# Expert phase: token tiles loaded by a plain DMA and transposed on the tensor engine through PSUM, with the copies out shared by the scalar and vector engines

A Trainium2 kernel in raw Bass, reviewed for correctness before it was run.

## The reference

~~~python
import numpy as np
import jax
import jax.numpy as jnp
def _softmax(x, axis=-1):
    return jax.nn.softmax(x, axis=axis)
def _gelu(x):
    return jax.nn.gelu(x, approximate=True)
def _silu(x):
    return jax.nn.silu(x)
def _sigmoid(x):
    return jax.nn.sigmoid(x)
def _layernorm(x, axis=-1, eps=1e-05):
    m = jnp.mean(x, axis=axis, keepdims=True)
    v = jnp.var(x, axis=axis, keepdims=True)
    return (x - m) / jnp.sqrt(v + eps)
def _scatter_add(tgt, idx, src, axis=0):
    return tgt.at[idx].add(src)
def _segment_sum(src, seg, n):
    return jax.ops.segment_sum(src, seg, n)
kernel_name = 'mk_seq_preln_d1_jaxref_r4_775e1c'
def setup_inputs(seed: int=0):
    np.random.seed(seed)
    _w = jnp.asarray
    def _L0_attn_setup():
        import jax, jax.numpy as jnp
        import numpy as np
        MAX_W, MIN_W = (120, 24)
        key = jax.random.key(seed)
        ks = jax.random.split(key, 11)
        B, S, D, H = (2, 512, 256, 16)
        hd = D // H
        s = 1.0 / float(np.sqrt(D))
        return {'x': jax.random.normal(ks[0], (B, S, D), jnp.float32), 'alpha': jnp.float32(0.1), 'Wq': jax.random.normal(ks[1], (D, D), jnp.float32) * s, 'bq': jnp.zeros((D,), jnp.float32), 'Wk': jax.random.normal(ks[2], (D, D), jnp.float32) * s, 'bk': jnp.zeros((D,), jnp.float32), 'Wv': jax.random.normal(ks[3], (D, D), jnp.float32) * s, 'bv': jnp.zeros((D,), jnp.float32), 'W_o': jax.random.normal(ks[4], (H, hd, hd), jnp.float32), 'Wfc': jax.random.normal(ks[5], (D, D), jnp.float32) * s, 'bfc': jnp.zeros((D,), jnp.float32)}
    _L0_attn_in = _L0_attn_setup()
    def _L0_ffn_setup():
        import jax, jax.numpy as jnp
        import numpy as np
        DIM = 256
        HID = 512
        OUT = 256
        NE = 8
        TOPK = 2
        def _xavier(key, shape):
            fan_in, fan_out = (shape[-2], shape[-1])
            lim = jnp.sqrt(6.0 / (fan_in + fan_out))
            return jax.random.uniform(key, shape, jnp.float32, -lim, lim)
        key = jax.random.key(seed)
        ks = jax.random.split(key, 8)
        X = jax.random.normal(ks[0], (4, 256, DIM), jnp.float32)
        W1 = _xavier(ks[1], (NE, DIM, HID))
        W3 = _xavier(ks[2], (NE, DIM, HID))
        W2 = _xavier(ks[3], (NE, HID, OUT))
        b1 = jnp.zeros((NE, HID), jnp.float32)
        b3 = jnp.zeros((NE, HID), jnp.float32)
        b2 = jnp.zeros((NE, OUT), jnp.float32)
        Wg = _xavier(ks[4], (DIM, NE))
        bg = jnp.zeros((NE,), jnp.float32)
        Wf = _xavier(ks[5], (OUT, OUT))
        bf = jnp.zeros((OUT,), jnp.float32)
        return {'X': X, 'W1': W1, 'b1': b1, 'W3': W3, 'b3': b3, 'W2': W2, 'b2': b2, 'Wg': Wg, 'bg': bg, 'Wf': Wf, 'bf': bf}
    _L0_ffn_in = _L0_ffn_setup()
    _d = {'L0_attn_x': _L0_attn_in['x'], 'L0_attn_alpha': _L0_attn_in['alpha'], 'L0_attn_Wq': _L0_attn_in['Wq'], 'L0_attn_bq': _L0_attn_in['bq'], 'L0_attn_Wk': _L0_attn_in['Wk'], 'L0_attn_bk': _L0_attn_in['bk'], 'L0_attn_Wv': _L0_attn_in['Wv'], 'L0_attn_bv': _L0_attn_in['bv'], 'L0_attn_W_o': _L0_attn_in['W_o'], 'L0_attn_Wfc': _L0_attn_in['Wfc'], 'L0_attn_bfc': _L0_attn_in['bfc'], 'L0_ffn_W1': _L0_ffn_in['W1'], 'L0_ffn_b1': _L0_ffn_in['b1'], 'L0_ffn_W3': _L0_ffn_in['W3'], 'L0_ffn_b3': _L0_ffn_in['b3'], 'L0_ffn_W2': _L0_ffn_in['W2'], 'L0_ffn_b2': _L0_ffn_in['b2'], 'L0_ffn_Wg': _L0_ffn_in['Wg'], 'L0_ffn_bg': _L0_ffn_in['bg'], 'L0_ffn_Wf': _L0_ffn_in['Wf'], 'L0_ffn_bf': _L0_ffn_in['bf']}
    _x0 = _d['L0_attn_x']
    _d['L0_attn_x'] = jax.random.normal(jax.random.fold_in(jax.random.key(seed), 1), (16, 512, 256), dtype=_x0.dtype)
    del _x0
    return _d
def reference(L0_attn_x, L0_attn_alpha, L0_attn_Wq, L0_attn_bq, L0_attn_Wk, L0_attn_bk, L0_attn_Wv, L0_attn_bv, L0_attn_W_o, L0_attn_Wfc, L0_attn_bfc, L0_ffn_W1, L0_ffn_b1, L0_ffn_W3, L0_ffn_b3, L0_ffn_W2, L0_ffn_b2, L0_ffn_Wg, L0_ffn_bg, L0_ffn_Wf, L0_ffn_bf):
    def _L0_attn_ref(x, alpha, Wq, bq, Wk, bk, Wv, bv, W_o, Wfc, bfc):
        import jax, jax.numpy as jnp
        import numpy as np
        MAX_W, MIN_W = (120, 24)
        B, S, D = x.shape
        H, hd, _ = W_o.shape
        fluct = jnp.abs(x[:, -1] - x[:, -2])
        a = jax.nn.sigmoid(alpha)
        ewma_prev = fluct[0, 0]
        signal = a * fluct.mean() + (1.0 - a) * ewma_prev
        scale = jax.nn.sigmoid(signal)
        w = jnp.floor(MIN_W + (MAX_W - MIN_W) * scale).astype(jnp.int32)
        half = w // 2
        q = (x @ Wq + bq).reshape(B, S, H, hd).transpose(0, 2, 1, 3)
        k = (x @ Wk + bk).reshape(B, S, H, hd).transpose(0, 2, 1, 3)
        v = (x @ Wv + bv).reshape(B, S, H, hd).transpose(0, 2, 1, 3)
        inv_sqrt = 1.0 / float(np.sqrt(hd))
        scores = jnp.einsum('bhqd,bhkd->bhqk', q, k) * inv_sqrt
        idx = jnp.arange(S)
        band = jnp.abs(idx[:, None] - idx[None, :]) <= half
        scores = jnp.where(band[None, None], scores, -1e+30)
        attn = jax.nn.softmax(scores, axis=-1)
        out = jnp.einsum('bhqk,bhkd->bhqd', attn, v)
        out = jnp.einsum('bhqd,hdk->bhqk', out, W_o)
        out = out.transpose(0, 2, 1, 3).reshape(B, S, D)
        return out @ Wfc + bfc
    def _L0_ffn_ref(X, W1, b1, W3, b3, W2, b2, Wg, bg, Wf, bf):
        import jax, jax.numpy as jnp
        import numpy as np
        DIM = 256
        HID = 512
        OUT = 256
        NE = 8
        TOPK = 2
        def _xavier(key, shape):
            fan_in, fan_out = (shape[-2], shape[-1])
            lim = jnp.sqrt(6.0 / (fan_in + fan_out))
            return jax.random.uniform(key, shape, jnp.float32, -lim, lim)
        gating = jax.nn.softmax(X @ Wg + bg, axis=-1)
        top_k_indices = jnp.argsort(gating, axis=-1)[..., -TOPK:]
        h1 = jnp.einsum('bsd,edh->bseh', X, W1) + b1
        h3 = jnp.einsum('bsd,edh->bseh', X, W3) + b3
        h = jax.nn.silu(h1 * h3)
        expert_outputs = jnp.einsum('bseh,eho->bseo', h, W2) + b2
        topk_out = jnp.take_along_axis(expert_outputs, top_k_indices[..., None], axis=2)
        topk_w = jnp.take_along_axis(gating, top_k_indices, axis=-1)
        mixed = jnp.sum(topk_w[..., None] * topk_out, axis=2)
        return mixed @ Wf + bf
    x = L0_attn_x
    x = x + _L0_attn_ref(_layernorm(x, axis=-1), L0_attn_alpha, L0_attn_Wq, L0_attn_bq, L0_attn_Wk, L0_attn_bk, L0_attn_Wv, L0_attn_bv, L0_attn_W_o, L0_attn_Wfc, L0_attn_bfc)
    x = x + _L0_ffn_ref(_layernorm(x, axis=-1), L0_ffn_W1, L0_ffn_b1, L0_ffn_W3, L0_ffn_b3, L0_ffn_W2, L0_ffn_b2, L0_ffn_Wg, L0_ffn_bg, L0_ffn_Wf, L0_ffn_bf)
    return x
_drawn_inputs = setup_inputs
def setup_inputs(seed=0):
    import zlib
    import numpy as np
    out = dict(_drawn_inputs(seed))
    spreads = {'L0_attn_bq': (0.0, 0.1),
     'L0_attn_bk': (0.0, 0.8),
     'L0_attn_bv': (0.0, 0.1),
     'L0_attn_bfc': (0.0, 0.1),
     'L0_ffn_b1': (0.0, 0.339),
     'L0_ffn_b3': (0.0, 0.34),
     'L0_ffn_b2': (0.0, 0.1),
     'L0_ffn_bg': (0.0, 0.313),
     'L0_ffn_bf': (0.0, 0.1)}
    factors = {}
    for name, (base, spread) in spreads.items():
        noise = np.random.default_rng([zlib.crc32(name.encode()), seed]).standard_normal(out[name].shape)
        drawn = base * np.exp(spread * noise) if base else spread * noise
        out[name] = jnp.asarray(drawn.astype(out[name].dtype))
    for name, factor in factors.items():
        out[name] = (out[name] * factor).astype(out[name].dtype)
    return out
~~~

## The kernel before

This version passed the check below.

Parts that the change does not touch are left out, as marked.

~~~python
import numpy as np
import concourse.bass as bass
from concourse import mybir
from contextlib import ExitStack
F32 = mybir.dt.float32
F16 = mybir.dt.float16
BF16 = mybir.dt.bfloat16
I32 = mybir.dt.int32
U32 = mybir.dt.uint32
U16 = mybir.dt.uint16
ALU = mybir.AluOpType
ACT = mybir.ActivationFunctionType
AX = mybir.AxisListType
P = 128
B, S, D, H, HD = 16, 512, 256, 16, 16
MAX_W, MIN_W = 120, 24
HALF_MAX = MAX_W // 2
NT = S // P
NC = D // P
PAIRS = H // 2
Q = 64
NK = S // Q
ROUNDS = 2 * NK
WIN = Q + 2 * HALF_MAX
MAX_LEAD = 3
VALUE_LAG = 2
HELD = 6
EPS = 1e-5
NE, HID, TOPK = 8, 512, 2
FT = 256
NB = FT // P
MIN_TILES = 2
FILL = MIN_TILES * FT
KC = HID // P
TOKENS = B * S
REGION = TOKENS + FILL
META = 6
M_TOKEN, M_GATE, M_SECOND = 0, 2, 4
USED = 4
ROW = 2 * D + META
NOWHERE = 1 << 20
NEG = -1e30
BOUND = 1.01 * float(np.sqrt(D * P))
W_TINY = 2.0 ** -30
X_SCALE = 2.0 ** 10
W_TOP = 2.0 ** 14
QK_TOP = 2.0 ** 11
M_SCALE = 2.0 ** 14
M_WQ, M_WK, M_WV, M_BQ, M_BK = range(5)
M_EB = 5
N_MAG = M_EB + 2 * NE
N_MATS, MAT = 3, NC * HID
# ... lines 53 to 58 left out
def wait(eng, sem, value):
    if value <= 0:
        return
    eng.wait_ge(sem, value)
def after(eng, sem, value):
    if isinstance(value, int) and value <= 0:
        return
    eng.wait_ge(sem, value)
LEAD_BATCHES = 2
FIRST_STEP, LAST_STEP = -1, B + 2
JOB_SLOTS = {0: ("V", 1, 0), 1: ("V", 1, 1), 2: ("T", 3, 0), 3: ("T", 3, 1), 4: ("D", -1, 0), 5: ("D", -1, 1), 6: ("QK", 3, 0),
# ... lines 70 to 82 left out
JOBS = shared_bank_jobs()
# ... lines 84 to 106 left out
T_COUNT, T_FIRST, T_FILL, T_LAST = range(4)
def fill(nc, sp, io, kept, e, s_fill):
    at = sp.value_load(kept["table"][0:1, T_FILL, e:e + 1], min_val=e * REGION, max_val=e * REGION + TOKENS)
    sp.dma_start(io["routed"][bass.ds(at, FILL), :].rearrange("(p b) r -> p b r", p=P), kept["fill_rows"][:]).then_inc(s_fill, 16)
def build_setup(nc, io, keep):
    with ExitStack() as ctx:
        def sb(name, shape, dt=F32):
            return ctx.enter_context(nc.sbuf_tensor(name, shape, dt))
        def sem(name):
            return ctx.enter_context(nc.semaphore(name))
# ... lines 117 to 143 left out
        p_w2t = ctx.enter_context(nc.psum_tensor("p_w2t", [P, 2, NC, HID], F32))
        p_w2f = ctx.enter_context(nc.psum_tensor("p_w2f", [P, 2, KC, D], F32))
# ... lines 146 to 153 left out
        LOADS = 16 * 17
# ... lines 155 to 185 left out
        def _(pool):
# ... lines 187 to 206 left out
            pool.wait_ge(s_mag, 1)
            nc.gpsimd.partition_all_reduce(mag_all[:], mag[:], P, bass.bass_isa.ReduceOp.max).then_inc(s_all, 1)
            pool.wait_ge(s_flu, 1)
            nc.gpsimd.partition_all_reduce(fluct_all[:], fluct[:], P, bass.bass_isa.ReduceOp.add).then_inc(s_all, 1)
        @block.scalar
        def _(act):
# ... lines 213 to 219 left out
            def copy_transposed(e):
                act.wait_ge(s_wt, e + 1)
                nc.scalar.activation(w2_t[e % 2][:], p_w2t[:, e % 2], ACT.Copy).then_inc(s_wtc, 1)
                if e + 2 < NE:
                    load_w2(e + 2)
            copy_transposed(0)
            for e in range(NE):
# ... lines 227 to 229 left out
                if e >= 2:
                    act.wait_ge(s_w2f[e % 2], 16 * (e // 2))
                nc.scalar.activation(w2f[e % 2][:], p_w2f[:, e % 2], ACT.Copy).then_inc(s_wfc, 1)
                act.wait_ge(s_wfc, e + 1)
                act.dma_start(io["w2f"][e], w2f[e % 2][:].rearrange("p c d -> p (c d)")).then_inc(s_w2f[e % 2], 16)
# ... lines 235 to 380 left out
def build_attention(nc, io, keep):
    with ExitStack() as ctx:
        def sb(name, shape, dt=F32):
            return ctx.enter_context(nc.sbuf_tensor(name, shape, dt))
        def pb(name, shape, dt=F32):
            return ctx.enter_context(nc.psum_tensor(name, shape, dt))
        def sem(name):
            return ctx.enter_context(nc.semaphore(name))
# ... lines 389 to 440 left out
        mag_dram = nc.dram_tensor("mag_dram", [NE, P, N_MATS], F32, kind="Internal").ap()
        qk_dram = nc.dram_tensor("qk_dram", [2, 2, NC, 2, 3, Q, S], F16, kind="Internal").ap()
# ... lines 443 to 459 left out
        STACK_DMAS, STAGE_DMAS = 4, 6
        MROW_DMAS = 4
        HALF = PAIRS // 2
        STEPS = range(FIRST_STEP, LAST_STEP + 1)
        @block.sync
        def _(sp):
# ... lines 466 to 468 left out
            def load_x(b):
                taken(sp, s_free, "D", b - HELD, 1)
                sp.dma_start(xt[b % HELD][:], io["x"][b].rearrange("(t p) d -> p t d", p=P)).then_inc(s_x[b % 2], 16)
            def stage(b, w):
                sp.wait_ge(s_qk, 4 * b + 2 * w + 2)
# ... lines 474 to 511 left out
            for i in STEPS:
# ... lines 513 to 535 left out
                if i == B - 1:
                    sp.wait_ge(s_wst, 48 * NE)
                    for part in range(2):
                        sp.dma_start(keep["w_first"][part][:], io["w_split"][0, part].rearrange("p (k c) -> p k c", k=N_MATS)).then_inc(s_mags, 16)
                    sp.dma_start(mags[:], io["w_mags"].rearrange("e p k -> p e k")).then_inc(s_mags, 16)
            sp.wait_ge(s_tab, 1)
# ... lines 542 to 545 left out
        def _(pool):
# ... lines 547 to 586 left out
            def scatter(b, j):
# ... lines 588 to 593 left out
                for t in range(NT):
                    nc.gpsimd.indirect_dma_start(out=io["routed"], out_offset=bass.IndirectOffsetOnAxis(
                        ap=slots[b % 3][:, j, t:t + 1], axis=0), in_=rows[b % 3][:, t, :].bitcast(U16), in_offset=None).then_inc(s_scat[b % 3], 16)
            def all_magnitudes(e):
                pool.wait_ge(s_wsum, e + 1)
# ... lines 599 to 602 left out
            def residual_bias(b):
                pool.wait_ge(s_xn, b + 1)
                nc.gpsimd.tensor_tensor(xt[b % HELD][:], xt[b % HELD][:], keep["bfc_row"][:, None, :].to_broadcast([P, NT, D]), ALU.add).then_inc(s_res, 1)
            def second_norm(b):
                pool.wait_ge(s_mv2, b + 1)
# ... lines 608 to 649 left out
        def _(act):
# ... lines 651 to 656 left out
            def transposed_hi(b, c):
# ... lines 658 to 660 left out
                act.wait_ge(s_full[bank], full)
                nc.scalar.activation(xh[b % 2][:, c, :], p_sh[:, bank, :], ACT.Copy).then_inc(s_xh, 1)
            def scaled_qk(b, k):
                bank, _, full = job("QK", b, k)
# ... lines 665 to 671 left out
            def scaled_values(b, k):
# ... lines 673 to 676 left out
                nc.scalar.activation(v[b % 3][:, 4 * k:4 * k + 4, :, 0:HD].rearrange("p j u d -> p (j u) d"),
                                     p_sh[:, bank, :].rearrange("p (n d) -> p n d", d=HD), ACT.Copy, scale=unscale[:, 2:3]).then_inc(s_free[bank], 1)
            def exps(b, n):
                r = ROUNDS * b + n
# ... lines 681 to 686 left out
            def maxima(b):
                bank, _, full = job("M", b, 0)
                act.wait_ge(s_full[bank], full)
                wait(act, s_mrow, 16 * MROW_DMAS * b)
                nc.scalar.activation(m_rows[:], p_sh[0:Q, bank, 0:P], ACT.Copy, scale=-1.0 / M_SCALE).then_inc(s_free[bank], 1)
            def gate_operand(b, c):
                bank, _, full = job("G", b, c)
                act.wait_ge(s_full[bank], full)
                nc.scalar.activation(xt2[:, c, :], p_sh[:, bank, :], ACT.Copy).then_inc(s_free[bank], 1)
            def high_rows(b):
                act.wait_ge(s_x2n, b + 1)
                wait(act, s_scat[b % 3], 128 * (b // 3))
                nc.scalar.activation(rows[b % 3][:, :, 0:D], x2n[:], ACT.Copy).then_inc(s_hi2, 1)
            def load_weights(e, k):
                if k == 0:
# ... lines 702 to 720 left out
            def scaled_weights(e, k):
                act.drain()
                if k == 0:
                    act.wait_ge(s_winv, e + 1)
                nc.scalar.activation(w_mat[:, k, :], w_mat[:, k, :], ACT.Copy, scale=w_inv[:, k:k + 1])
                act.drain()
                nc.scalar.activation(w_hi[:, k, :], w_mat[:, k, :], ACT.Copy).then_inc(s_whi, 1)
            def copy_ranks(b):
                bank, _, full = job("R", b, 0)
                act.wait_ge(s_full[bank], full)
                wait(act, s_placed, b)
                nc.scalar.activation(ranks[:].rearrange("p a t e -> p (a t e)"), p_sh[:, bank, 0:2 * NT * NE], ACT.Copy).then_inc(s_free[bank], 1)
            def gate_exp(b):
                act.wait_ge(s_lg, b + 1)
# ... lines 735 to 741 left out
            for i in STEPS:
                for n in range(ROUNDS):
# ... lines 744 to 762 left out
                    if exists(i - 1):
                        if n in (10, 11):
                            gate_operand(i - 1, n - 10)
                        if n == 11:
                            high_rows(i - 1)
                    if loaded_expert(i) is not None:
                        if n in (8, 9, 10):
                            load_weights(loaded_expert(i), n - 8)
                        if n in (13, 14, 15):
                            squares(loaded_expert(i), n - 13)
                    if split_expert(i) is not None:
                        if n in (0, 2):
                            spread_magnitudes(split_expert(i), n // 2)
# ... lines 776 to 778 left out
        def _(dve):
# ... lines 780 to 802 left out
            def norm_part_stats(b, tiles):
                dve.wait_ge(s_x[b % 2], 16 * (b // 2 + 1))
                part_stats(xt[b % HELD], st1, tiles)
            def transposed_lo(b, c):
                bank, _, _ = job("T", b, c)
# ... lines 808 to 846 left out
            def residual(b, k):
# ... lines 848 to 852 left out
                nc.vector.tensor_tensor(x2[:, 2 * k:2 * k + 2, :], p_sh[:, bank, :].rearrange("p (t d) -> p t d", t=2),
                                        xt[b % HELD][:, 2 * k:2 * k + 2, :], ALU.add).then_inc(s_free[bank], 1)
            def second_norm(b):
                dve.wait_ge(s_rs2, b + 1)
# ... lines 857 to 878 left out
            def choose(b, j):
# ... lines 880 to 892 left out
                if j == 0:
                    nc.vector.scalar_tensor_tensor(gates[:], one[0][:], -2.0, gates[:], ALU.mult, ALU.add)
                else:
                    nc.vector.tensor_tensor(chosen[:], one[0][:], one[1][:], ALU.add).then_inc(s_ch, 1)
            def expert_tables():
                dve.wait_ge(s_placed, B)
                table = keep["table"]
                counts = keep["runs"][:, 0, :]
                nc.vector.tensor_scalar(cnt_i[:], counts, float(FT - 1), None, ALU.add)
                nc.vector.memset(first_f[:], 0.0)
                nc.vector.scalar_tensor_tensor(fill_f[:], keep["expert_row"][:], float(REGION), counts, ALU.mult, ALU.add)
                dve.drain()
                nc.vector.tensor_scalar(cnt_i[:], cnt_i[:], FT.bit_length() - 1, None, ALU.logical_shift_right)
                nc.vector.tensor_scalar(table[:, T_FILL, :], fill_f[:], -float(REGION), None, ALU.add)
                dve.drain()
# ... lines 908 to 915 left out
            def expert_scales():
# ... lines 917 to 933 left out
                def over_parts(x):
                    return x[:, :, None].to_broadcast([P, NE, KC])
                nc.vector.tensor_tensor(keep["undo"][:], keep["undo13"][:, 0, :], keep["undo13"][:, 1, :], ALU.mult)
                nc.vector.tensor_tensor(keep["b13"][:, 0], keep["b13"][:, 0], over_parts(keep["undo13"][:, 1, :]), ALU.mult)
# ... lines 938 to 949 left out
            for i in STEPS:
                for n in range(ROUNDS):
                    r = max_round(i, n)
                    if r is not None:
                        row_max(r)
                    if exists(i + 3):
# ... lines 956 to 978 left out
                    if exists(i - 1):
# ... lines 980 to 983 left out
                        if n == 15:
                            logits(i - 1)
                    if split_expert(i) is not None:
                        if n == 5:
                            magnitudes(split_expert(i))
# ... lines 989 to 997 left out
            dve.drain()
        @block.tensor
        def _(pe):
            def shared(stage, b, k):
# ... lines 1002 to 1004 left out
            def transposes(stage, b, c, src, ready):
# ... lines 1006 to 1008 left out
                for t in range(NT):
                    last = nc.tensor.transpose(p_sh[:, bank, P * t:P * t + P], src[:, t, P * c:P * c + P], keep["ident"][:])
                last.then_inc(s_full[bank], 1)
            def project(b, k):
# ... lines 1013 to 1018 left out
                for j, (w, x) in enumerate(terms):
                    for c in range(NC):
                        last = nc.tensor.matmul(p_sh[:, bank, :], w[:, c, P * m:P * m + P], x[b % 2][:, c, :],
                                                start=(j == 0 and c == 0), stop=(j == 2 and c == NC - 1))
                last.then_inc(s_full[bank], 1)
            def values(b, k):
                terms = [(xh, keep["wv_hi"]), (xh, keep["wv_lo"]), (xl, keep["wv_hi"])]
                bank = shared("V", b, k)
                for j in range(4):
                    q0 = Q * (4 * k + j)
                    for term, (x, w) in enumerate(terms):
                        for c in range(NC):
                            for half in range(2):
                                last = nc.tensor.matmul(p_sh[Q * half:Q * half + Q, bank, P * j:P * j + P], x[b % 2][:, c, q0:q0 + Q],
                                                        w[:, c, P * half:P * half + P], start=(term == 0 and c == 0),
                                                        stop=(term == 2 and c == NC - 1), tile_position=(0, Q * half), skip_group_check=True)
                last.then_inc(s_full[bank], 1)
            def masked_scores(scores, n, left, right, depth):
                gk, k = n // NK, n % NK
                lo, hi, off = window(k)
                for e in range(2):
                    for half in range(2):
                        out = scores[Q * half:Q * half + Q, e, 0:2 * WIN].rearrange("p (s w) -> p s w", s=2)[:, :, 0:hi - lo]
                        nc.tensor.matmul(out, keep["ident_bf"][Q * e:Q * e + Q, Q * e:Q * e + Q],
                                         keep["mask"][Q * e:Q * e + Q, None, off:off + hi - lo].to_broadcast([Q, 2, hi - lo]), start=True,
                                         stop=False, tile_position=(Q * e, Q * half), skip_group_check=True)
                for s in range(2):
                    for e in range(2):
                        for half in range(2):
                            pr, rows_of = HALF * half + 2 * gk + s, slice(Q * e, Q * e + depth)
                            last = nc.tensor.matmul(scores[Q * half:Q * half + Q, e, WIN * s:WIN * s + hi - lo],
                                                    left[rows_of, pr, Q * k:Q * k + Q], right[rows_of, pr, lo:hi], start=False, stop=True,
                                                    tile_position=(Q * e, Q * half), skip_group_check=True)
# ... lines 1052 to 1063 left out
            def weigh_values(r):
# ... lines 1065 to 1072 left out
                for g in range(4):
                    for half in range(2):
                        rows_of = slice(Q * half, Q * half + Q)
                        last = nc.tensor.matmul(p_out[32 * g:32 * g + 32, half, lo:hi], v[b % 3][rows_of, k, 4 * gk + g, :],
                                                probs[r % 3][rows_of, g, 0:hi - lo], start=(k == 0), stop=(k == NK - 1),
                                                tile_position=(Q * half, 32 * g), skip_group_check=True)
                last.then_inc(s_pv, 1)
            def transpose_max(b):
                bank = shared("M", b, 0)
                pe.wait_ge(s_mx, ROUNDS * b + ROUNDS)
                nc.tensor.transpose(p_sh[:, bank, 0:P], mx[:, b % 2, :], keep["ident"][:]).then_inc(s_full[bank], 1)
            def output(b, k):
                bank = shared("D", b, k)
                if k == 0:
                    pe.wait_ge(s_att, 2 * b + 2)
                for t in (2 * k, 2 * k + 1):
                    for a in range(NC):
                        last = nc.tensor.matmul(p_sh[:, bank, D * (t % 2):D * (t % 2 + 1)], att[:, a, P * t:P * t + P],
                                                keep["wc"][:, a, :], start=(a == 0), stop=(a == NC - 1))
                last.then_inc(s_full[bank], 1)
            def gate_logits(b):
# ... lines 1094 to 1096 left out
                for t in range(NT):
                    for c in range(NC):
                        last = nc.tensor.matmul(p_sh[:, bank, 8 * t:8 * t + 8], xt2[:, c, P * t:P * t + P], keep["wg"][:, c, :],
                                                start=(c == 0), stop=(c == NC - 1))
                last.then_inc(s_full[bank], 1)
            def rank(b):
                bank = shared("R", b, 0)
                pe.wait_ge(s_ch, b + 1)
                flat = chosen[:].rearrange("p t e -> p (t e)")
                nc.tensor.matmul(p_sh[:, bank, 0:NT * NE], keep["before_bf"][:], flat, start=True, stop=True)
                nc.tensor.matmul(p_sh[:, bank, NT * NE:2 * NT * NE], keep["ones_bf"][:], flat, start=True, stop=True).then_inc(s_full[bank], 1)
            for b in range(LEAD_BATCHES):
                for c in range(NC):
# ... lines 1110 to 1114 left out
            for i in STEPS:
                for n in range(ROUNDS):
                    r = max_round(i, n)
                    if r is not None:
                        score_for_max(r)
                    if exists(i):
                        score_for_exp(i, n)
                    r = value_round(i, n)
                    if r is not None:
                        weigh_values(r)
                    if exists(i + 1):
# ... lines 1126 to 1137 left out
                        if n in (10, 11):
                            transposes("G", i - 1, n - 10, x2n, s_x2n)
                        if n == 14:
                            gate_logits(i - 1)
                    if exists(i - 2) and n == 7:
                        rank(i - 2)
def build_kept(nc, ctx):
    def sb(name, shape, dt=F32):
        return ctx.enter_context(nc.sbuf_tensor(name, shape, dt))
    keep = {"ident": sb("ident", [P, P]), "ident_h": sb("ident_h", [P, P], F16), "bf_row": sb("bf_row", [P, D]),
            "runs": sb("runs", [P, NT + 1, NE]), "expert_row": sb("expert_row", [P, NE])}
    return keep
def build_attention_kept(nc, ctx, keep):
    def sb(name, shape, dt=F32):
        return ctx.enter_context(nc.sbuf_tensor(name, shape, dt))
    for n in ("q", "k", "v"):
        keep[f"w{n}_hi"] = sb(f"w{n}_hi", [P, NC, D], F16)
        keep[f"w{n}_lo"] = sb(f"w{n}_lo", [P, NC, D], F16)
    keep["wc"] = sb("wc", [P, NC, D])
    keep["wg"] = sb("wg", [P, NC, 8])
    keep["bg_row"] = sb("bg_row", [P, 8])
    keep["bfc_row"] = sb("bfc_row", [P, D])
    keep["before_bf"] = sb("before_bf", [P, P], BF16)
    keep["ones_bf"] = sb("ones_bf", [P, P], BF16)
    keep["token"] = sb("token", [P, NT])
    keep["region_row"] = sb("region_row", [P, NE])
    keep["ident_bf"] = sb("ident_bf", [P, P], BF16)
    keep["mask"] = sb("mask", [P, WIN], BF16)
    keep["neg_half"] = sb("neg_half", [P, NT])
    keep["half"] = sb("half", [P, N_MATS])
    keep["unscale"] = sb("unscale", [P, 4])
    keep["qk_bias"] = sb("qk_bias", [P, 2 * NC])
    keep["qs"] = [sb(f"qs{p}", [P, PAIRS, S], F16) for p in range(2)]
    keep["ks"] = [sb(f"ks{p}", [P, PAIRS, S], F16) for p in range(2)]
    keep["v"] = [sb(f"v{p}", [P, NK, H // 2, 2 * HD]) for p in range(3)]
    keep["mx"] = sb("mx", [P, 2, P])
def build_experts(nc, io, kept):
    with ExitStack() as ctx:
        def sb(name, shape, dt=F32):
            return ctx.enter_context(nc.sbuf_tensor(name, shape, dt))
        def pb(name, shape, dt=F32):
            return ctx.enter_context(nc.psum_tensor(name, shape, dt))
        def sem(name):
            return ctx.enter_context(nc.semaphore(name))
        w = [kept["w_first"]] + [[sb(f"w_{n}{e}", [P, N_MATS, MAT], F16) for n in ("hi", "lo")] for e in range(1, NE)]
        columns, opener = sb("columns", [P, 2, NC, FT], U16), sb("opener", [1, 2], U16)
        words = sb("words", [P, NB, USED], U16)
        tokens, nought = sb("tokens", [P, NB], I32), sb("nought", [P, 1], I32)
        xt = sb("xt_parts", [P, 2, NC, FT], F16)
        t1 = [sb(f"t1_{m}", [P, FT]) for m in range(KC)]
        t3 = [sb(f"t3_{q}", [P, 2, FT]) for q in range(2)]
        hf = [sb(f"hf_{q}", [P, 2, FT]) for q in range(2)]
        h = [sb(f"h_{n}", [P, KC, FT], F16) for n in ("hi", "lo")]
        y = sb("y", [P, NB, D])
        yw = sb("yw", [P, NB, D])
        p_h = pb("p_h", [P, KC, 2, FT])
        p_y = pb("p_y", [P, NB, D])
        s_w = [sem(f"s_w{e}") for e in range(NE)]
        s_fill, s_rows, s_words, s_tc = sem("s_fill"), sem("s_rows"), sem("s_words"), sem("s_tc")
        s_h, s_t1, s_p, s_hi, s_lo = (sem(n) for n in ("s_h13", "s_t1", "s_prod", "s_hhi", "s_hlo"))
        s_r, s_y, s_yw, s_tok = sem("s_result"), sem("s_y"), sem("s_yw"), sem("s_tokens")
        s_sc = [sem(f"s_ysc{b}") for b in range(NB)]
        block = ctx.enter_context(nc.Block())
        MAX_TILES = TOKENS // FT
        XT_PARTS = 1
        def load_count(eng, e):
            return eng.value_load(kept["table"][0:1, T_COUNT, e:e + 1], min_val=MIN_TILES, max_val=MAX_TILES)
        def load_first(eng, e):
            return eng.value_load(kept["table"][0:1, T_FIRST, e:e + 1], min_val=MIN_TILES * e, max_val=MAX_TILES * e)
        def load_last(eng, e):
            return eng.value_load(kept["table"][0:1, T_LAST, e:e + 1], min_val=MIN_TILES * (e + 1) - 1, max_val=MAX_TILES * (e + 1) - 1)
        def tiles(eng, body):
            for e in range(NE):
                body(e, load_last(eng, e - 1) if e else None, e - 1)
                count, first = load_count(eng, e), load_first(eng, e)
                with eng.Fori(0, count - 1) as j:
                    body(e, first + j, e)
            return load_last(eng, NE - 1)
        @block.sync
        def _(sp):
            def weights(e):
                for part in range(2):
                    sp.dma_start(w[e][part][:], io["w_split"][e, part].rearrange("p (k c) -> p k c", k=N_MATS)).then_inc(s_w[e], 16)
            def load(at, g):
                after(sp, s_tc, g)
                sp.dma_start(opener[:], io["routed"][bass.ds(at, 1), 0:2]).then_inc(s_rows, 16)
                sp.dma_start_transpose(columns[:].rearrange("p a c f -> p (a c) f"), io["routed"][bass.ds(at, FT), 0:2 * D]).then_inc(s_rows, 16)
            for e in range(NE):
                if e:
                    sp.wait_ge(s_fill, 16 * e)
                load(e * REGION, load_first(sp, e) if e else 0)
                if e + 1 < NE:
                    fill(nc, sp, io, kept, e + 1, s_fill)
                    weights(e + 1)
                count, first = load_count(sp, e), load_first(sp, e)
                with sp.Fori(0, count - 1) as j:
                    load(e * REGION + FT + j * FT, first + j + 1)
            last_tile = load_last(sp, NE - 1)
            load(0, last_tile + 1)
        @block.tensor
        def _(pe):
            def hidden(e, p, m):
                if m == 0:
                    pe.wait_ge(s_tc, XT_PARTS if p is None else XT_PARTS * p + 2 * XT_PARTS)
                if m % 2 == 0 and p is not None:
                    pe.wait_ge(s_p, KC * p + m + 2)
                for k in range(2):
                    for n, (a, x) in enumerate(((0, 0), (0, 1), (1, 0))):
                        for c in range(NC):
                            last = nc.tensor.matmul(p_h[:, m, k, :], w[e][a][:, k, HID * c + P * m:HID * c + P * m + P], xt[:, x, c, :],
                                                    start=(n == 0 and c == 0), stop=(n == 2 and c == NC - 1))
                last.then_inc(s_h, 1)
            def result(e, g, m):
                if m == 0:
                    after(pe, s_y, g)
                if m % 2 == 0:
                    pe.wait_ge(s_lo, 2 * g + m // 2 + 1)
                for b in range(NB):
                    for n, (a, v) in enumerate(((0, 0), (0, 1), (1, 0))):
                        last = nc.tensor.matmul(p_y[:, b, :], h[a][:, m, P * b:P * b + P], w[e][v][:, 2, D * m:D * m + D],
                                                start=(m == 0 and n == 0 and b == 0), stop=(m == KC - 1 and n == 2),
                                                skip_group_check=True)
                if m % 2:
                    last.then_inc(s_r, 1)
            def body(e, p, before):
                if e and before != e:
                    pe.wait_ge(s_w[e], 32)
                hidden(e, p, 0)
                hidden(e, p, 1)
                if p is not None:
                    result(before, p, 0)
                hidden(e, p, 2)
                hidden(e, p, 3)
                if p is not None:
                    for m in range(1, KC):
                        result(before, p, m)
            last_tile = tiles(pe, body)
            for m in range(KC):
                result(NE - 1, last_tile, m)
        @block.scalar
        def _(act):
            def first_factor(e, g, m):
                act.wait_ge(s_h, KC * g + m + 1)
                nc.scalar.activation(t1[m][:], p_h[:, m, 0, :], ACT.Identity, bias=kept["b13"][:, 0, e, m:m + 1],
                                     scale=kept["undo"][:, e:e + 1]).then_inc(s_t1, 1)
            def silu(e, g, p, q):
                act.wait_ge(s_p, KC * g + 2 * q + 2)
                nc.scalar.activation(hf[q][:], t3[q][:], ACT.Silu)
                act.drain()
                if p is not None:
                    act.wait_ge(s_r, 2 * p + q + 1)
                nc.scalar.activation(h[0][:, 2 * q:2 * q + 2, :], hf[q][:], ACT.Copy, scale=kept["h_scale"][:, e:e + 1]).then_inc(s_hi, 1)
            def load_words(at, g):
                after(act, s_tok, NB * g)
                act.dma_start(words[:], io["routed"][bass.ds(at, FT), 2 * D:2 * D + USED].rearrange("(b p) r -> p b r", p=P)).then_inc(s_words, 16)
            def weighted(g):
                act.wait_ge(s_words, 16 * g + 16)
                act.wait_ge(s_y, g + 1)
                for b in range(NB):
                    after(act, s_sc[b], 16 * g)
                    nc.scalar.activation(yw[:, b, :], y[:, b, :], ACT.Copy,
                                         scale=words[:, b, M_GATE:M_GATE + 2].bitcast(F32)).then_inc(s_yw, 1)
            def body(e, p, at):
                g = 0 if p is None else p + 1
                first_factor(e, g, 0)
                first_factor(e, g, 1)
                if p is not None:
                    load_words(at, p)
                first_factor(e, g, 2)
                first_factor(e, g, 3)
                silu(e, g, p, 0)
                silu(e, g, p, 1)
                if p is not None:
                    weighted(p)
            at = None
            for e in range(NE):
                body(e, load_last(act, e - 1) if e else None, at)
                count, first = load_count(act, e), load_first(act, e)
                with act.Fori(0, count - 1) as j:
                    body(e, first + j, e * REGION + j * FT)
                at = e * REGION + count * FT - FT
            last_tile = load_last(act, NE - 1)
            load_words(at, last_tile)
            weighted(last_tile)
        @block.vector
        def _(dve):
            def copy_columns(g):
                dve.wait_ge(s_rows, 32 * g + 32)
                after(dve, s_h, KC * g)
                nc.vector.tensor_copy(xt[:], columns[:].bitcast(F16)).then_inc(s_tc, 1)
            def product(e, g, m):
                dve.wait_ge(s_t1, KC * g + m + 1)
                nc.vector.scalar_tensor_tensor(t3[m // 2][:, m % 2, :], p_h[:, m, 1, :], kept["b13"][:, 1, e, m:m + 1], t1[m][:],
                                               ALU.add, ALU.mult).then_inc(s_p, 1)
            def split(e, g, q):
                dve.wait_ge(s_hi, 2 * g + q + 1)
                nc.vector.scalar_tensor_tensor(h[1][:, 2 * q:2 * q + 2, :], hf[q][:], kept["h_scale"][:, e:e + 1], h[0][:, 2 * q:2 * q + 2, :],
                                               ALU.mult, ALU.subtract).then_inc(s_lo, 1)
            def take_result(e, g):
                dve.wait_ge(s_r, 2 * g + 2)
                after(dve, s_yw, NB * g)
                nc.vector.scalar_tensor_tensor(y[:], p_y[:], kept["undo2"][:, e:e + 1],
                                               kept["b2_rows"][:, e, None, :].to_broadcast([P, NB, D]), ALU.mult, ALU.add).then_inc(s_y, 1)
            def body(e, p, before):
                g = 0 if p is None else p + 1
                for m in range(KC - 1):
                    product(e, g, m)
                copy_columns(g + 1)
                product(e, g, KC - 1)
                split(e, g, 0)
                if p is not None:
                    take_result(before, p)
                split(e, g, 1)
            copy_columns(0)
            take_result(NE - 1, tiles(dve, body))
        @block.gpsimd
        def _(pool):
            def body(g):
                for b in range(NB):
                    if b == 0:
                        after(pool, s_sc[NB - 1], 16 * g)
                    pool.wait_ge(s_yw, NB * g + (b + 1))
                    nc.gpsimd.tensor_tensor(tokens[:, b:b + 1], words[:, b, M_TOKEN:M_TOKEN + 2].bitcast(I32),
                                            nought[:], ALU.add).then_inc(s_tok, 1)
                    pool.drain()
                    nc.gpsimd.indirect_dma_start(out=io["out"].rearrange("b s d -> (b s) d"), out_offset=bass.IndirectOffsetOnAxis(
                        ap=tokens[:, b:b + 1], axis=0), in_=yw[:, b, :], in_offset=None,
                        bounds_check=TOKENS - 1, oob_is_err=False, compute_op=ALU.add).then_inc(s_sc[b], 16)
            nc.gpsimd.memset(nought[:], 0)
            pool.drain()
            last_tile = load_last(pool, NE - 1)
            body(0)
            with pool.Fori(1, last_tile + 1) as g:
                body(g)
            for b in range(NB):
                pool.wait_ge(s_sc[b], 16 * last_tile + 16)
def build_routing_kept(nc, ctx, keep):
    def sb(name, shape, dt=F32):
        return ctx.enter_context(nc.sbuf_tensor(name, shape, dt))
    keep["b_mag"] = sb("b_mag", [P, 2, NE])
    keep["w_first"] = [sb(f"w_first_{n}", [P, N_MATS, MAT], F16) for n in ("hi", "lo")]
    keep["fill_rows"] = sb("fill_rows", [P, FILL // P, ROW], U16)
    keep["undo"] = sb("undo", [P, NE])
    keep["redo3"] = sb("redo3", [P, NE])
    keep["b13"] = sb("b13", [P, 2, NE, KC])
    keep["b2_rows"] = sb("b2_rows", [P, NE, D])
    keep["h_scale"] = sb("h_scale", [P, NE])
# ... lines 1385 to 1387 left out
def build_program(nc, io):
    io = dict(io)
    io["routed"] = nc.dram_tensor("routed", [NE * REGION, ROW], U16, kind="Internal").ap()
    io["w2f"] = nc.dram_tensor("w2f_scratch", [NE, P, MAT], F32, kind="Internal").ap()
    io["w_split"] = nc.dram_tensor("w_split", [NE, 2, P, N_MATS * MAT], F16, kind="Internal").ap()
    io["w_mags"] = nc.dram_tensor("w_mags", [NE, P, N_MATS], F32, kind="Internal").ap()
    with ExitStack() as ctx:
        kept = build_kept(nc, ctx)
        build_routing_kept(nc, ctx, kept)
        with ExitStack() as inner:
            build_attention_kept(nc, inner, kept)
            build_setup(nc, io, kept)
            build_attention(nc, io, kept)
        build_experts(nc, io, kept)
_INS = {"x": "L0_attn_x", "alpha": "L0_attn_alpha", "Wq": "L0_attn_Wq", "bq": "L0_attn_bq", "Wk": "L0_attn_Wk", "bk": "L0_attn_bk",
        "Wv": "L0_attn_Wv", "bv": "L0_attn_bv", "W_o": "L0_attn_W_o", "Wfc": "L0_attn_Wfc", "bfc": "L0_attn_bfc",
        "W1": "L0_ffn_W1", "b1": "L0_ffn_b1", "W3": "L0_ffn_W3", "b3": "L0_ffn_b3", "W2": "L0_ffn_W2", "b2": "L0_ffn_b2",
        "Wg": "L0_ffn_Wg", "bg": "L0_ffn_bg", "Wf": "L0_ffn_Wf", "bf": "L0_ffn_bf"}
def kernel(**inputs):
# ... lines 1407 to 1412 left out
    for name, given in _INS.items():
# ... lines 1414 to 1425 left out
        io[name] = nc.dram_tensor(f"in_{name}", a.shape, _mybir.dt.from_np(a.dtype), kind="ExternalInput").ap()
    io["out"] = nc.dram_tensor("out_0", [B, S, D], _mybir.dt.float32, kind="ExternalOutput").ap()
# ... lines 1428 to 1431 left out
~~~

## The change

The expert phase needs each tile of 256 routed tokens with features on the partitions. Instead of a transposing DMA, the new version loads the rows as they lie into `tile_rows`. The tensor engine then transposes eight 128×128 fp16 blocks into a PSUM tile `p_t`. The scalar engine moves the high halves into `xt[:, 0]` and the vector engine moves the low halves into `xt[:, 1]`. Transposes run one tile ahead of the hidden-layer matmuls, and `XT_PARTS = 2` makes the consumers wait for both copies.

~~~diff
--- before.py
+++ after.py
@@ -1179,9 +1179,9 @@
             return ctx.enter_context(nc.psum_tensor(name, shape, dt))
         def sem(name):
             return ctx.enter_context(nc.semaphore(name))
         w = [kept["w_first"]] + [[sb(f"w_{n}{e}", [P, N_MATS, MAT], F16) for n in ("hi", "lo")] for e in range(1, NE)]
-        columns, opener = sb("columns", [P, 2, NC, FT], U16), sb("opener", [1, 2], U16)
+        tile_rows = sb("tile_rows", [P, NB, 2 * D], U16)
         words = sb("words", [P, NB, USED], U16)
         tokens, nought = sb("tokens", [P, NB], I32), sb("nought", [P, 1], I32)
         xt = sb("xt_parts", [P, 2, NC, FT], F16)
         t1 = [sb(f"t1_{m}", [P, FT]) for m in range(KC)]
@@ -1191,16 +1191,18 @@
         y = sb("y", [P, NB, D])
         yw = sb("yw", [P, NB, D])
         p_h = pb("p_h", [P, KC, 2, FT])
         p_y = pb("p_y", [P, NB, D])
+        p_t = pb("p_t", [P, 2, NC, FT], F16)
         s_w = [sem(f"s_w{e}") for e in range(NE)]
         s_fill, s_rows, s_words, s_tc = sem("s_fill"), sem("s_rows"), sem("s_words"), sem("s_tc")
+        s_t = sem("s_t")
         s_h, s_t1, s_p, s_hi, s_lo = (sem(n) for n in ("s_h13", "s_t1", "s_prod", "s_hhi", "s_hlo"))
         s_r, s_y, s_yw, s_tok = sem("s_result"), sem("s_y"), sem("s_yw"), sem("s_tokens")
         s_sc = [sem(f"s_ysc{b}") for b in range(NB)]
         block = ctx.enter_context(nc.Block())
         MAX_TILES = TOKENS // FT
-        XT_PARTS = 1
+        XT_PARTS = 2
         def load_count(eng, e):
             return eng.value_load(kept["table"][0:1, T_COUNT, e:e + 1], min_val=MIN_TILES, max_val=MAX_TILES)
         def load_first(eng, e):
             return eng.value_load(kept["table"][0:1, T_FIRST, e:e + 1], min_val=MIN_TILES * e, max_val=MAX_TILES * e)
@@ -1218,11 +1220,10 @@
             def weights(e):
                 for part in range(2):
                     sp.dma_start(w[e][part][:], io["w_split"][e, part].rearrange("p (k c) -> p k c", k=N_MATS)).then_inc(s_w[e], 16)
             def load(at, g):
-                after(sp, s_tc, g)
-                sp.dma_start(opener[:], io["routed"][bass.ds(at, 1), 0:2]).then_inc(s_rows, 16)
-                sp.dma_start_transpose(columns[:].rearrange("p a c f -> p (a c) f"), io["routed"][bass.ds(at, FT), 0:2 * D]).then_inc(s_rows, 16)
+                after(sp, s_t, g)
+                sp.dma_start(tile_rows[:], io["routed"][bass.ds(at, FT), 0:2 * D].rearrange("(b p) r -> p b r", p=P)).then_inc(s_rows, 16)
             for e in range(NE):
                 if e:
                     sp.wait_ge(s_fill, 16 * e)
                 load(e * REGION, load_first(sp, e) if e else 0)
@@ -1235,8 +1236,17 @@
             last_tile = load_last(sp, NE - 1)
             load(0, last_tile + 1)
         @block.tensor
         def _(pe):
+            def transposes(g):
+                pe.wait_ge(s_rows, 16 * g + 16)
+                after(pe, s_tc, XT_PARTS * g)
+                for part in range(2):
+                    for c in range(NC):
+                        for b in range(NB):
+                            last = nc.tensor.transpose(p_t[:, part, c, P * b:P * b + P], tile_rows[:, b, D * part + P * c:D * part + P * c + P].bitcast(F16),
+                                                       kept["ident_h"][:])
+                last.then_inc(s_t, 1)
             def hidden(e, p, m):
                 if m == 0:
                     pe.wait_ge(s_tc, XT_PARTS if p is None else XT_PARTS * p + 2 * XT_PARTS)
                 if m % 2 == 0 and p is not None:
@@ -1265,18 +1275,25 @@
                 hidden(e, p, 0)
                 hidden(e, p, 1)
                 if p is not None:
                     result(before, p, 0)
+                transposes(1 if p is None else p + 2)
                 hidden(e, p, 2)
                 hidden(e, p, 3)
                 if p is not None:
                     for m in range(1, KC):
                         result(before, p, m)
+            transposes(0)
             last_tile = tiles(pe, body)
             for m in range(KC):
                 result(NE - 1, last_tile, m)
         @block.scalar
         def _(act):
+            def high_columns(g):
+                act.wait_ge(s_t, g + 1)
+                after(act, s_h, KC * g)
+                nc.scalar.activation(xt[:, 0], p_t[:, 0], ACT.Copy).then_inc(s_tc, 1)
+            high_columns(0)
             def first_factor(e, g, m):
                 act.wait_ge(s_h, KC * g + m + 1)
                 nc.scalar.activation(t1[m][:], p_h[:, m, 0, :], ACT.Identity, bias=kept["b13"][:, 0, e, m:m + 1],
                                      scale=kept["undo"][:, e:e + 1]).then_inc(s_t1, 1)
@@ -1303,8 +1320,9 @@
                 first_factor(e, g, 1)
                 if p is not None:
                     load_words(at, p)
                 first_factor(e, g, 2)
+                high_columns(g + 1)
                 first_factor(e, g, 3)
                 silu(e, g, p, 0)
                 silu(e, g, p, 1)
                 if p is not None:
@@ -1321,11 +1339,11 @@
             weighted(last_tile)
         @block.vector
         def _(dve):
             def copy_columns(g):
-                dve.wait_ge(s_rows, 32 * g + 32)
+                dve.wait_ge(s_t, g + 1)
                 after(dve, s_h, KC * g)
-                nc.vector.tensor_copy(xt[:], columns[:].bitcast(F16)).then_inc(s_tc, 1)
+                nc.vector.tensor_copy(xt[:, 1], p_t[:, 1]).then_inc(s_tc, 1)
             def product(e, g, m):
                 dve.wait_ge(s_t1, KC * g + m + 1)
                 nc.vector.scalar_tensor_tensor(t3[m // 2][:, m % 2, :], p_h[:, m, 1, :], kept["b13"][:, 1, e, m:m + 1], t1[m][:],
                                                ALU.add, ALU.mult).then_inc(s_p, 1)
~~~

## The check

The check is the build for the chip, then a run in the instruction-level simulator with its race detector on. The run must end, and the outputs must be finite and agree with the reference within bounds. The ways it can end:

A. it passes
B. a data race: two accesses to the same memory (SBUF, PSUM or DRAM) that nothing orders, a PSUM bank conflict among them
C. a semaphore race: a wait that different increments can meet, or an increment or clear that is not ordered with a wait and can change what the wait sees
D. deadlock or hang: instructions wait on each other for ever, whether the build finds the cycle, the simulator stops, or the run times out
E. NaN or inf turns up in an output or on the way
F. wrong values: finite, but they differ from the reference by more than the check allows
G. a read of memory that was never written or still holds another tile's data, or an access out of bounds
H. the build refuses the kernel: no space, an operand or instruction that the hardware rules do not allow, or a check of the builder such as low-precision accumulation
I. the chip stops the program with an error

## The review, before the run

**Layout and dtypes.** `tile_rows[p, b, :]` holds token `128*b + p`. The block at `D * part + P * c` lands in `p_t[:, part, c, P*b:P*b+P]`, which is the old `(a c) f` order. Input, identity and output are all fp16, the output step is one and its runs are even, so the two-byte transpose writes are legal. Values pass through unchanged. `ident_h` lives in `build_kept`, so it outlasts attention; its write is among the omitted lines and is assumed.

**Space.** `tile_rows` takes 2048 bytes per partition, as `columns` did. In PSUM, `p_h` takes 4 banks, `p_y` 1 and `p_t` 1: 2·2·256·2 bytes = 2048, exactly one bank. The total is 6 of 8.

**`tile_rows`.** Load g waits `after(sp, s_t, g)`, so transposes g-1 are finished. PE waits `s_rows >= 16*g + 16`, and only one load is ever in flight. Safe.

**Trip counts.** With L the last tile, loads run 0..L+1, including the closing `load(0, last_tile + 1)`. Transposes run 0, 1, then p+2 up to L+1. Both copies run 0..L+1. All agree, and the dummy tile reads rows that exist.

**`s_tc`.** Two engines add one each per tile. Neither can run ahead, because copy g needs transposes g, which wait `after(pe, s_tc, XT_PARTS * g)`. Reaching 2(g+1) therefore needs both copies of every tile up to g. `hidden` waits 2 on the first tile and 2p+4 later, which is right.

**`xt`.** Both copies of tile g wait `s_h >= KC * g`, so every hidden matmul of tile g-1 has read it. Safe.

**`p_t` between PE and its readers.** PE overwrites only after both copies of the previous tile. The readers wait `s_t >= g + 1`. Safe.

**Deadlock.** `transposes(p + 2)` needs load p+2, which needs transposes p+1, issued one body earlier. Its `s_tc` value was already awaited by `hidden(e, p, 0)`. ACT and DVE wait for `hidden` 3 of the current tile, and that waits on neither of their later instructions. No cycle.

**Fill against load.** The fill wait on SP still precedes an expert's first load. The chain to `load_words` still holds through `s_rows`, `s_t`, `s_tc` and `s_h`.

**`p_t` between its two readers.** This place deserves the least trust. `p_t[:, 0]` is bytes 0..1023 and `p_t[:, 1]` is bytes 1024..2047 of the same bank, on all 128 partitions.

The scalar engine runs `nc.scalar.activation(xt[:, 0], p_t[:, 0], ACT.Copy)`. The vector engine runs `nc.vector.tensor_copy(xt[:, 1], p_t[:, 1])`. Both wait for the same two things, `s_t >= g + 1` and `s_h >= KC * g`, and neither waits for the other.

On tile 0 both are released by the single `s_t` increment. On later tiles `transposes(g+1)` precedes `hidden` 2 and 3, so the fourth `s_h` increment usually releases both together. Each reads 512 elements per partition, roughly half a microsecond, so they overlap on essentially every tile.

The Trainium skill, page "PSUM — Partial Sum Buffer", counts this as a bank collision: ScalarE and VectorE on one bank and quadrant collide even when both read and the columns differ. The surrounding expert code avoids it. `first_factor` and `product` share bank m of `p_h`, but `product` waits on `s_t1`. Separate banks for the two parts would fit, as would one copy waiting on the other. No line of code closes this suspicion. What remains open is whether the race detector treats two reads of one bank as a conflict.

**Chances.** A 0.32, B 0.54, C 0.04, D 0.02, E 0.01, F 0.02, G 0.02, H 0.02, I 0.01.

Forecast: B

## The result

The version failed with a data race.

~~~text
PsumBankConflict: PSUM bank conflict (core 0): Activation READ(p_t) and the earlier DVE READ(p_t) both use PSUM bank 5, partitions 0-31, and nothing orders them: the earlier instruction is DVE instruction #1289 and engine Activation is only synchronized with DVE instructions through #1288. Two engines may not access one 2048-byte PSUM bank within the same 32-partition quadrant at the same time, reads included and whether or not their bytes overlap (here partitions 0-127 on DVE and 0-127 on Activation): the bank is one single-ported RAM per partition and the hardware does not arbitrate. On trn2 the NEFF runs to completion and NRT reports TRAINIUM_NC_ERROR_TYPE_PSUM_COLLISION (NRT_EXEC_COMPLETED_WITH_ERR, code 1004), a colliding read can return corrupted data and a colliding Activation or DVE write is mostly dropped; measured for every pairing of a PE write, an Activation read or write and a DVE read or write in one block, clean across quadrants and across banks. Order the two with a semaphore wait, or put them on different banks. (neuron-cc's scheduler fences such pairs, in a pass concourse does not run; Tile serializes the accesses to each PSUM bank.)
Prior Instruction I-22560 : DVE TensorCopy wait:S[s_t]>=1 out=[dt.float16@xt_parts_set+512:[[1024, 128], [1, 512]]] in=[dt.float16@p_t_set+512:[[1024, 128], [1, 512]]]  update:S[s_tc]++1
Current Instruction I-21206 : ACT Activation wait:S[s_t]>=1 out=[dt.float16@xt_parts_set:[[1024, 128], [1, 512]]] in=[dt.float16@p_t_set:[[1024, 128], [1, 512]], 0, 1, 0] func=ActivationFunctionType.Copy  update:S[s_tc]++1
~~~

## The repair

A later version passed the same check. Against the failing version:

~~~diff
--- before.py
+++ after.py
@@ -1186,19 +1186,19 @@
         xt = sb("xt_parts", [P, 2, NC, FT], F16)
         t1 = [sb(f"t1_{m}", [P, FT]) for m in range(KC)]
         t3 = [sb(f"t3_{q}", [P, 2, FT]) for q in range(2)]
         hf = [sb(f"hf_{q}", [P, 2, FT]) for q in range(2)]
         h = [sb(f"h_{n}", [P, KC, FT], F16) for n in ("hi", "lo")]
         y = sb("y", [P, NB, D])
         yw = sb("yw", [P, NB, D])
         p_h = pb("p_h", [P, KC, 2, FT])
         p_y = pb("p_y", [P, NB, D])
-        p_t = pb("p_t", [P, 2, NC, FT], F16)
+        p_t = pb("p_t", [P, 2, 2 * NC, FT], F16)
         s_w = [sem(f"s_w{e}") for e in range(NE)]
         s_fill, s_rows, s_words, s_tc = sem("s_fill"), sem("s_rows"), sem("s_words"), sem("s_tc")
         s_t = sem("s_t")
         s_h, s_t1, s_p, s_hi, s_lo = (sem(n) for n in ("s_h13", "s_t1", "s_prod", "s_hhi", "s_hlo"))
         s_r, s_y, s_yw, s_tok = sem("s_result"), sem("s_y"), sem("s_yw"), sem("s_tokens")
         s_sc = [sem(f"s_ysc{b}") for b in range(NB)]
         block = ctx.enter_context(nc.Block())
         MAX_TILES = TOKENS // FT
         XT_PARTS = 2
@@ -1285,19 +1285,19 @@
             transposes(0)
             last_tile = tiles(pe, body)
             for m in range(KC):
                 result(NE - 1, last_tile, m)
         @block.scalar
         def _(act):
             def high_columns(g):
                 act.wait_ge(s_t, g + 1)
                 after(act, s_h, KC * g)
-                nc.scalar.activation(xt[:, 0], p_t[:, 0], ACT.Copy).then_inc(s_tc, 1)
+                nc.scalar.activation(xt[:, 0], p_t[:, 0, 0:NC], ACT.Copy).then_inc(s_tc, 1)
             high_columns(0)
             def first_factor(e, g, m):
                 act.wait_ge(s_h, KC * g + m + 1)
                 nc.scalar.activation(t1[m][:], p_h[:, m, 0, :], ACT.Identity, bias=kept["b13"][:, 0, e, m:m + 1],
                                      scale=kept["undo"][:, e:e + 1]).then_inc(s_t1, 1)
             def silu(e, g, p, q):
                 act.wait_ge(s_p, KC * g + 2 * q + 2)
                 nc.scalar.activation(hf[q][:], t3[q][:], ACT.Silu)
                 act.drain()
@@ -1336,19 +1336,19 @@
                 at = e * REGION + count * FT - FT
             last_tile = load_last(act, NE - 1)
             load_words(at, last_tile)
             weighted(last_tile)
         @block.vector
         def _(dve):
             def copy_columns(g):
                 dve.wait_ge(s_t, g + 1)
                 after(dve, s_h, KC * g)
-                nc.vector.tensor_copy(xt[:, 1], p_t[:, 1]).then_inc(s_tc, 1)
+                nc.vector.tensor_copy(xt[:, 1], p_t[:, 1, 0:NC]).then_inc(s_tc, 1)
             def product(e, g, m):
                 dve.wait_ge(s_t1, KC * g + m + 1)
                 nc.vector.scalar_tensor_tensor(t3[m // 2][:, m % 2, :], p_h[:, m, 1, :], kept["b13"][:, 1, e, m:m + 1], t1[m][:],
                                                ALU.add, ALU.mult).then_inc(s_p, 1)
             def split(e, g, q):
                 dve.wait_ge(s_hi, 2 * g + q + 1)
                 nc.vector.scalar_tensor_tensor(h[1][:, 2 * q:2 * q + 2, :], hf[q][:], kept["h_scale"][:, e:e + 1], h[0][:, 2 * q:2 * q + 2, :],
                                                ALU.mult, ALU.subtract).then_inc(s_lo, 1)
             def take_result(e, g):
~~~

## Which parts matter

Each of these was run through the same check:

- only the part of the repair at lines 1195 to 1195 (from `p_t = pb("p_t", [P, 2, NC, FT], F16)`) of the failing version: was refused by the build ("AssertionError: activation free size mismatch: AP[0] has 512 elements per partition, AP[1] has 1024 elements per partition /   line 1419, in build_program: build_experts(nc, io, kept) /   line 1289, in build_experts: @block.scalar")
- only the part of the repair at lines 1294 to 1294 (from `nc.scalar.activation(xt[:, 0], p_t[:, 0], ACT.Copy).then_inc(s_tc, 1)`) of the failing version: failed with a data race, as before
- only the part of the repair at lines 1345 to 1345 (from `nc.vector.tensor_copy(xt[:, 1], p_t[:, 1]).then_inc(s_tc, 1)`) of the failing version: failed with a data race, as before
- the repair without its part at lines 1195 to 1195 (from `p_t = pb("p_t", [P, 2, NC, FT], F16)`) of the failing version: failed with a data race, as before
- the repair without its part at lines 1294 to 1294 (from `nc.scalar.activation(xt[:, 0], p_t[:, 0], ACT.Copy).then_inc(s_tc, 1)`) of the failing version: was refused by the build ("AssertionError: activation free size mismatch: AP[0] has 512 elements per partition, AP[1] has 1024 elements per partition /   line 1419, in build_program: build_experts(nc, io, kept) /   line 1289, in build_experts: @block.scalar")
- the repair without its part at lines 1345 to 1345 (from `nc.vector.tensor_copy(xt[:, 1], p_t[:, 1]).then_inc(s_tc, 1)`) of the failing version: was refused by the build ("AssertionError: tensor_copy free size mismatch: AP[0] has 512 elements per partition, AP[1] has 1024 elements per partition /   line 1419, in build_program: build_experts(nc, io, kept) /   line 1340, in build_experts: @block.vector")

## Why

**The fault.** `p_t = pb("p_t", [P, 2, NC, FT], F16)` holds 2 · 2 · 256 fp16 values per partition, which is 2048 bytes. That is exactly one PSUM bank. `p_h` fills four banks and `p_y` a fifth, so `p_t` is the sixth, the "PSUM bank 5" of the message.

Part 0 occupies bytes 0 to 1023 of that bank and part 1 bytes 1024 to 2047, on all 128 partitions. Two engines drain the two parts:

- Scalar: `nc.scalar.activation(xt[:, 0], p_t[:, 0], ACT.Copy)`
- Vector: `nc.vector.tensor_copy(xt[:, 1], p_t[:, 1])`

Each waits for `s_t >= g + 1` and `s_h >= KC * g`. Neither waits for anything the other signals. Both increment `s_tc`, but only the tensor engine waits on it.

**How the message comes about.** Both printed instructions wait for `S[s_t]>=1`, so they are the copies of g = 0, `high_columns(0)` and `copy_columns(0)`. For that tile the `s_h` wait is for 0 and `after` drops it.

`transposes(0)` issues eight transposes, and the last one raises `s_t` to 1. That single increment releases both copies. The vector copy reads `p_t_set+512`, which in fp16 elements is byte 1024. The scalar copy reads from the start of the tensor.

The bytes are disjoint, but the bank and the quadrants are shared. Activation is synchronized with DVE only through #1288, and the vector copy is #1289.

**What the repair does.** `p_t = pb("p_t", [P, 2, 2 * NC, FT], F16)` makes each part 2 · 2 · 256 · 2 = 2048 bytes. Part 0 now fills one bank and part 1 the next, for 7 banks of 8 in use. The copies still run without an order between them, but on different banks. This cures the conflict; it does not merely quiet the check.

The transposes still write only `c` below `NC`, so the upper half of each bank is unused padding. The slices `p_t[:, 0, 0:NC]` and `p_t[:, 1, 0:NC]` keep each copy at 512 elements and off that padding.

**What the runs of parts decide.**

- The slices without the wider tensor fail with the same race, each alone or both together. On the old shape, `0:NC` selects what was read before.
- The wider tensor without the scalar slice is refused with a size mismatch of 512 against 1024 in the activation. Without only the vector slice, `tensor_copy` is refused in the same way.

The line for `p_t` is therefore the part that removes the race, though it did not build alone; the two slices fit the copies to the wider tensor, which the build refuses without them. Nothing else of the change had to move: the load, the transposes, the semaphore counts and `XT_PARTS = 2` stand in the version that passed.

**What is not settled.** Keeping one bank and making one copy wait for the other should also remove the conflict; this was not run. The message reports a missing order, not a measured overlap, so no run shows how often the two reads would meet.

## On a chip

Yes, if the reads overlap in time, which one shared release on the first tile invites: the Trainium skill, page "PSUM — Partial Sum Buffer", records that a ScalarE read and a VectorE read of one bank and quadrant raise a collision even on disjoint columns, that the run then ends with status 1004, and that colliding readers mostly get wrong data. The tool message gives the same status and says that a colliding read can return corrupted data. This kernel itself was not shown running on a chip.

## The review in hindsight

The review was right, and the deciding step was to do two things in turn. It worked out the size of `p_t`, "exactly one bank", and then asked not only what orders the writer against each reader but what orders the two readers: "neither waits for the other". It named the pair of instructions, the tile-0 release and the cure by separate banks that the repair uses.

Its remaining doubt was "whether the race detector treats two reads of one bank as a conflict", which left 0.32 on passing. The check was described as covering PSUM bank conflicts, and the hardware rule the review had just stated includes reads, so that doubt deserved less weight.

The claim that the copies "overlap on essentially every tile" rests on estimated timing that no run shows. The verdict did not need it, since a missing order on tile 0 is enough.

The waits and counts on which it closed the other points as safe (`tile_rows`, the trip counts, `s_tc`, `xt`, the deadlock chain) are unchanged in the version that passed.

## What to carry to other kernels

When the draining of one PSUM tile is divided between ScalarE and VectorE, compute the byte range of each share and see whether they fall in different 2048-byte banks or different 32-partition quadrants. Disjoint columns of one bank and quadrant do not help, and reads count against reads. A semaphore that releases both readers orders each of them after the writes it signals but not against one another. If banks are free, padding each share to whole banks that start at a bank boundary takes this conflict away; each copy still needs its order against the writer, and the copies must slice off the padding so that their sizes match.
